# A change to a kernel

A Trainium2 kernel in raw Bass. Each change is traced through the code before it is run; then its result is given, and at the end why.

## The inputs

The reference program's inputs, by name, type and shape:

~~~text
x: float32 [8, 100, 256]
ctx_1024: float32 [8, 361, 256]
L0_xattn_Wq: float32 [256, 256]
L0_xattn_bq: float32 [256]
L0_xattn_Wk: float32 [256, 256]
L0_xattn_bk: float32 [256]
L0_xattn_Wv: float32 [256, 256]
L0_xattn_bv: float32 [256]
L0_xattn_Wp: float32 [256, 256]
L0_xattn_bp: float32 [256]
L0_ffn_ln_gamma: float32 [256]
L0_ffn_ln_beta: float32 [256]
L0_ffn_router_w: float32 [8, 256]
L0_ffn_gate_up_w: float32 [8, 1536, 256]
L0_ffn_down_w: float32 [8, 256, 768]
L0_ffn_shared_gate_up_w: float32 [512, 256]
L0_ffn_shared_down_w: float32 [256, 256]
L1_xattn_W: float32 [256, 256]
L1_xattn_b: float32 [256]
L1_ffn_router_w: float32 [8, 256]
L1_ffn_w1: float32 [8, 256, 1024]
L1_ffn_b1: float32 [8, 1024]
L1_ffn_w2: float32 [8, 1024, 256]
L1_ffn_b2: float32 [8, 256]
~~~

## The kernel

This version passes the check below. Parts that the changes do not touch are left out, as marked.

~~~python
import math
from collections import namedtuple
from contextlib import ExitStack
import numpy as np
import concourse.bass as bass
from concourse import mybir
NB, TOK, C = 8, 100, 256
KEYS = 361
HEADS = 16
HD = C // HEADS
KC = 2
P = 128
NE = 8
KCH = 3
KR = -(-KEYS // KCH)
KLAST = KEYS - (KCH - 1) * KR
FF0 = 768
FFS = 256
GU = 2 * FF0
FC0 = FF0 // P
PARTS = 3
GUP = GU // PARTS
EW = KC * GU + FC0 * C
TOPK = 2
ROWS0 = P // 2
EDGES0 = NB * TOK // ROWS0
TILES = (TOPK * NB * TOK + NE * (ROWS0 - 1)) // ROWS0
STEPS = TILES // 2
SLOTS = TILES * ROWS0
FF1 = 1024
FC1 = FF1 // P
HU = P // 2
NG = C // HU
HG = HU // HD
KV = HU + HG
NT = NB * TOK
HT = NT // 2
LOGITS0 = (7, NG * KV)
LOGITS1 = (3, C)
SHARED_BANKS = (3, 5, 4, 4, 3, 5, 4, 7)
WB = 4
PAY = 2 * C
PIECES = NB
PW = 2 * TOK
PIECE_BANKS = (0, 1, 2, 6)
WARM = 16
EPS = 1e-5
NEVER = -1e30
LONE = NB - 2
MOMENTS = 3
BANK = 512
CAP = math.ceil(1.5 * NB * TOK / NE)
HALF = CAP // 2
CONST = [("ident", P), ("minus_half", 1), ("headmask", KC * KV), ("earlier", P), ("ones", P), ("expert_m", NB * NE),
         ("tile_edge", NE * (TILES // 2)), ("tile_no", TILES), ("halves_first", TILES), ("count", HALF), ("edges0", EDGES0),
         ("edges1", 2), ("token", NB)]
CONST_EARLY = P + 1 + KC * KV
CONST_AT = {}
_at = 0
for _n, _w in CONST:
    CONST_AT[_n] = (_at, _w)
    _at += _w
CONST_W = _at
def constants():
    c = {n: np.zeros((P, w), np.float32) for n, w in CONST}
    c["ident"][:] = np.eye(P)
    part_head = np.arange(P) // HD
    for g in range(KC):
        c["headmask"][:, g * KV:g * KV + HU] = part_head[:, None] % HG == part_head[None, :HU]
        c["headmask"][:, g * KV + HU:(g + 1) * KV] = part_head[:, None] % HG == np.arange(HG)[None, :]
    t = np.arange(P)
    c["earlier"][:] = (t[:, None] < t[None, :]) & (t[None, :] < TOK) & (t[:, None] < TOK)
    c["ones"][:] = 1.0
    c["expert_m"][:] = np.tile(np.arange(NE) - NE, NB)
    c["tile_edge"][:] = np.tile(ROWS0 * np.arange(TILES // 2), NE)
# ... lines 76 to 83 left out
def after(eng, sem, n):
    if isinstance(n, int) and n <= 0:
        return
    eng.wait_ge(sem, n)
Beat = namedtuple("Beat", "n half pair")
def beat(j, k):
    return Beat(2 * j + k, k % 2, j + k // 2)
SEMS = """
# ... lines 92 to 98 left out
zero_pad
logits_done centred exponentials routing_step gap gap_exp hots_ready rank_done rank_copied
onehots_ready ids_done index_ready tile_off slots_ready
sh_up_done sh_silu sh_hid sh_down_done x1s_ready
# ... lines 103 to 105 left out
x2_ready moments3 rstd3 xn3_ready xn3_transposed xn3T_ready
cn_done cn_ready qk_done qkT_ready score_done score_max neg_max p_ready p_recip p_transposed pT_ready
pc_done pcT_ready out1_done x_plus_b x3_ready moments4 rstd4 xn4_made xn4_transposed xn4T_ready
w_0 w_1 w_2 w_3 gathered_0 gathered_1 gathered_2 gathered_3 gathered_4 gathered_5 gathered_6 gathered_7 xe_transposed xeT_ready up1_done gelu_done down1_done yT_ready yT_transposed
y1_ready y1_even y1_odd x3_stored
""".split()
Sems = namedtuple("Sems", SEMS)
def two_layers(nc, x_d, ctx_d, proj_w_d, bias_d, rows_d, routers_d, shared_w_d, experts_d, wx_d, bx_d,
               w1_d, b1_d, w2_d, b2_d, consts_d, out_d):
    f32, u32, i32 = mybir.dt.float32, mybir.dt.uint32, mybir.dt.int32
    ACT, ALU, AX = mybir.ActivationFunctionType, mybir.AluOpType, mybir.AxisListType
    ds = bass.ds
    ctx = ExitStack()
    with ctx:
        def sb(name, cols, dt=f32, rows=P):
            return ctx.enter_context(nc.sbuf_tensor(name, [rows, cols], dt))
        s = Sems(*[ctx.enter_context(nc.semaphore(n)) for n in SEMS])
        xg_dram = nc.dram_tensor("rows_of_layer0", (NT, C), f32, kind="Internal").ap()
        yg_dram = nc.dram_tensor("results_by_slot0", (SLOTS, C), f32, kind="Internal").ap()
        xe_dram = nc.dram_tensor("rows_of_layer1", (NT, PAY), f32, kind="Internal").ap()
        out_rows = out_d.rearrange("n t c -> (n t) c")
        wres = sb("wres", NE * EW)
        YG = NB
        LATE = 2
        class Region:
            def __init__(self, lo, hi, over=wres):
                self.at, self.hi, self.over = lo, hi, over
            def take(self, cols, rows=P):
                ap = self.over[0:rows, self.at:self.at + cols]
                self.at += cols
                assert self.at <= self.hi
                return ap
# ... lines 138 to 165 left out
        consts = sb("consts", CONST_W)
        def const(name, rows=P):
            at, w = CONST_AT[name]
            return consts[0:rows, at:at + w]
        x_sb = sb("x_sb", NB * C, rows=TOK)
        routers = sb("routers", 2 * KC * NE)
        b1 = sb("b1", NE * FC1)
        b2 = sb("b2", NE * KC)
        bx = sb("bx", KC)
        others = ExitStack()
        def other(name, cols, rows=P):
            return others.enter_context(nc.sbuf_tensor(name, [rows, cols], f32))
# ... lines 178 to 183 left out
        CH = PARTS * KC + FC0 // 2
# ... lines 185 to 218 left out
        xbp = rs.take(C, TOK)
        n2 = rs.take(C, TOK)
        kq_m = sb("kq_m", 4 * HEADS, rows=KR)
        kq_s = sb("kq_s", 4 * HEADS, rows=KR)
        q_r = sb("q_r", HEADS, rows=TOK)
        den = sb("den", NG * HG, rows=TOK)
        bn0 = sb("bn0", 6 * NB, rows=TOK)
        mv0 = sb("mv0", 2 * NB, rows=TOK)
        ve0 = sb("ve0", NB, rows=TOK)
        rstd0 = sb("rstd0", NB, rows=TOK)
        shift0 = sb("shift0", NB, rows=TOK)
        bn = {i: sb(f"bn{i}", 6, rows=TOK) for i in (1, 3, 4)}
        mv = {i: sb(f"mv{i}", 2, rows=TOK) for i in (1, 3, 4)}
        ve = {i: sb(f"ve{i}", 1, rows=TOK) for i in (1, 3, 4)}
        rstd = {i: sb(f"rstd{i}", 1, rows=TOK) for i in (1, 3, 4)}
        p_max = sb("p_max", 1, rows=TOK)
        p_neg = sb("p_neg", 1, rows=TOK)
        p_sum = [sb(f"p_sum{i}", 1, rows=TOK) for i in range(2)]
        p_rec = [sb(f"p_rec{i}", 1, rows=TOK) for i in range(2)]
        be = {n: sb("rt_" + n, NB * NE, rows=TOK) for n in "cent exp eq eqm masked half".split()}
        hot12 = sb("hot12", TOPK * NB * NE, rows=TOK)
        be["hot1"], be["hot2"] = hot12[:, 0:NB * NE], hot12[:, NB * NE:]
        tb = {n: sb("rt_" + n, NB, rows=TOK) for n in "max sum rec idx top2 gap second pgap egap gden g1 g2 pos halfno".split()}
        pairs = {n: sb("rt_" + n, TOPK * NB, rows=TOK) for n in "rank tile place tilen".split()}
        PAD = NB // 2
        sums = [sb(f"choices{w}", (PAD + NB + 2) * NE, rows=TOK) for w in (1, 2, 4, 8)]
        def blocks(w, first, n):
            return sums[w][:, first * NE:(first + n) * NE]
        hots = blocks(0, PAD + 1, NB + 1)
        table_cell = sb("table_cell", 1, rows=1)
        over_edge = sb("over_edge", NE * (TILES // 2))
        edge_scan = sb("edge_scan", NE * (TILES // 2) + 1)
        index0 = sb("index0", STEPS, u32)
        tile_cmp = sb("tile_cmp", TILES * NE, rows=1)
        tile_expert = sb("tile_expert", TILES, rows=1)
        tile_off = sb("tile_off", TILES, i32, rows=1)
        slots0 = sb("slots0", TOPK * NB, u32, rows=TOK)
        tokens = sb("tokens", 2 * NE, u32, rows=HALF)
        slot_w = sb("slot_w", 2 * NE, rows=HALF)
        psum = ctx.enter_context(nc.psum_tensor("psum", [P, 8 * BANK], f32))
        def bank(n, cols=BANK, rows=P, at=0):
            return psum[0:rows, n * BANK + at:n * BANK + at + cols]
        ident = const("ident")
        def split(ap, n):
            return ap.rearrange("p (n m) -> p n m", n=n)
        def each(ap, m):
            return ap.unsqueeze(2).to_broadcast([ap.shape[0], ap.shape[1], m])
        def gu_part(off, k, j):
            return wres[:, ds(off + (k * GU + j * GUP), GUP)]
        def dn_part(off, m):
            return wres[:, ds(off + (KC * GU + m * C), C)]
        def row(t, n, w=C):
            return t[:, ds(n * w, w)]
        def ctx_half(n):
            return (s.ctx_0, s.ctx_1, s.ctx_2)[n % 3]
        def xn4(n):
            return pay[:, n * PAY:n * PAY + C]
        def x3(n):
            return pay[:, n * PAY + C:(n + 1) * PAY]
        def xe_part(e, m, lo, hi):
            return xe[e][:, m * PAY + lo:m * PAY + hi]
        def gathered(e):
            return (s.gathered_0, s.gathered_1, s.gathered_2, s.gathered_3, s.gathered_4, s.gathered_5, s.gathered_6, s.gathered_7)[e]
        def keys_in(n):
            return (s.cx_0, s.cx_1, s.cx_2, s.cx_3)[n % 4]
        def stages(t, n):
            return [t - back if 0 <= t - back < NB else None for back in range(n)]
        def run_tiles(eng, step):
            step(beat(0, 0))
            with eng.Fori(0, STEPS // 2 - 1, 1) as j:
                for k in range(1, 3):
                    step(beat(j, k))
            step(beat(0, STEPS - 1))
        def is_int(b, n):
            return isinstance(b.n, int) and b.n == n
        def step_of(b, by):
            return Beat(b.n + by, (b.half + by) % 2, None)
        def offset(eng, i, upper):
            return eng.value_load(tile_off[0:1, ds(i.n * 2 + upper, 1)], min_val=0, max_val=(NE - 1) * EW)
        def dn_pair(off, q):
            return wres[:, ds(off + (KC * GU + q * GUP), GUP)]
# ... lines 300 to 303 left out
        def _(sp):
            def load_weights(n, sem):
                at = slice(n * KC * C, (n + 1) * KC * C)
                sp.dma_start(proj_w[:, at], proj_w_d[:, at]).then_inc(sem, 16)
            def load_ctx(n):
                sp.dma_start(split(ctxT[n], KC)[:, :, 0:KEYS],
                             ctx_d[n, :, :].rearrange("p (k n) -> p k n", k=KC)).then_inc(ctx_half(n), 16)
# ... lines 311 to 318 left out
            sp.dma_start(x_sb[:, 4 * C:], x_d[:, 4 * C:]).then_inc(s.x_in, 16)
            sp.dma_start(routers[:, :], routers_d).then_inc(s.rows_in, 16)
            sp.dma_start(bx[:, :], bx_d).then_inc(s.rows_in, 16)
            def load_expert(n):
                sp.dma_start(wres[:, n * EW:(n + 1) * EW], experts_d[n, :, :]).then_inc(s.experts_in, 16)
# ... lines 324 to 337 left out
            def load_keys(n):
                after(sp, keys_in(n), 16 * (n // 4))
                sp.dma_start(cT[n], ctx_d[n, :, :]).then_inc(keys_in(n), 16)
            load_keys(0)
            def store_result(i):
                after(sp, s.y_copied, i.n + 1)
                sp.dma_start(yg_dram[ds(i.n * P, P), :], y_sb[i.half][:, :]).then_inc((s.y_even, s.y_odd)[i.half], 16)
# ... lines 345 to 350 left out
            def load_layer1(e):
                sem = (s.w_0, s.w_1, s.w_2, s.w_3)[e % WB]
                sp.dma_start(w1[e % WB], w1_d[e, :, :]).then_inc(sem, 16)
                sp.dma_start(w2[e % WB], w2_d[e, :, :]).then_inc(sem, 16)
# ... lines 355 to 360 left out
            for n in range(NB):
                after(sp, s.x3_ready, n + 1)
                sp.dma_start(out_d[n, :, :], x3(n)).then_inc(s.x3_stored, 16)
                after(sp, s.xn4_made, n + 1)
                sp.dma_start(xe_dram[n * TOK:(n + 1) * TOK, :], pay[:, n * PAY:(n + 1) * PAY]).then_inc(s.rows_stored, 16)
# ... lines 366 to 372 left out
        def _(pool):
            def tt(out, a, b, op):
                return nc.gpsimd.tensor_tensor(out, a, b, op)
            def inverse_deviation(kind, n, steps, rstd_sem):
                after(pool, steps, MOMENTS * (n + 1))
                tt(rstd[kind][:, :], ve[kind][:, :], const("minus_half", TOK), ALU.pow).then_inc(rstd_sem, 1)
            def first_deviations(lo, hi):
                after(pool, s.moments0, 2 * hi + 1 + lo // 2)
                tt(rstd0[:, lo:hi], ve0[:, lo:hi], const("minus_half", TOK).to_broadcast([TOK, hi - lo]), ALU.pow).then_inc(s.rstd0, 1)
            def beat_a(t):
                a, b, c, d = stages(t, 4)
# ... lines 384 to 400 left out
                if a is not None:
                    after(pool, s.kq_max, a + 1)
                    tt(split(kq, 4 * HEADS), split(kq, 4 * HEADS), each(kq_m[:, :], HD), ALU.subtract).then_inc(s.kq_centered, 1)
                if a == 0:
                    first_deviations(2, 4)
# ... lines 406 to 430 left out
            def gather(n):
                for k in range(TOPK):
                    nc.gpsimd.indirect_dma_start(
                        out=yg[n][:, k * C:(k + 1) * C], out_offset=None, in_=yg_dram,
                        in_offset=bass.IndirectOffsetOnAxis(ap=slots0[:, k * NB + n:k * NB + n + 1], axis=0)
                    ).then_inc(gathered(n), 16)
# ... lines 437 to 455 left out
            def gather_rows1(e):
                for m in range(2):
                    nc.gpsimd.indirect_dma_start(
                        out=xe_part(e, m, 0, PAY), out_offset=None, in_=xe_dram,
                        in_offset=bass.IndirectOffsetOnAxis(ap=tokens[:, 2 * e + m:2 * e + m + 1], axis=0),
                        bounds_check=NT - 1, oob_is_err=False).then_inc(gathered(e), 16)
# ... lines 462 to 471 left out
        def _(act):
            def copy(out, in_):
                return nc.scalar.copy(out, in_)
            def load_ctx(n):
                act.dma_start(split(ctxT[n % 3], KC)[:, :, 0:KEYS],
                              ctx_d[n, :, :].rearrange("p (k n) -> p k n", k=KC)).then_inc(ctx_half(n), 16)
# ... lines 478 to 484 left out
            def first_norms(lo, hi):
                after(act, s.shift0, lo // 2)
                for n in range(lo, hi):
                    nc.scalar.activation(row(rows_sb, n), row(x_sb, n), ACT.Identity, bias=shift0[:, n:n + 1],
                                         scale=rstd0[:, n:n + 1]).then_inc(s.xn_ready, 1)
            def transposed_rows(n):
                after(act, s.xn_transposed, n + 1)
                after(act, s.kq_done, n)
                copy(split(xnT, KC)[:, :, 0:TOK], split(bank(4, KC * TOK), KC)).then_inc(s.xnT_ready, 1)
            def gate(i):
                after(act, s.sh_up_done, i + 1)
                after(act, s.sh_hid, i - 3)
                nc.scalar.activation(sh_sg[i % 4], bank(PIECE_BANKS[i % 4], PW), ACT.Silu).then_inc(s.sh_silu, 1)
            def load_table(func):
                nc.scalar.activation(table_cell[:, :], const("minus_half", 1), func)
# ... lines 500 to 536 left out
            def result(i):
                stored = (s.y_even, s.y_odd)[i.half]
                after(act, s.down_done, i.n + 1)
                after(act, stored, 16 * (i.pair + 1))
                copy(y_sb[i.half][:, :], bank(5, C)).then_inc(s.y_copied, 1)
            def upper_down(i):
                off = offset(act, i, 1)
                after(act, s.down_done, i.n)
                for q in range(FC0 // 2):
                    copy(wt[PARTS * KC + q][:, :], dn_pair(off, q)).then_inc(s.wt_dn, 1)
            def tile(i):
                for j in range(PARTS):
                    after(act, s.gu_done, PARTS * i.n + j + 1)
                    if j == 0:
                        after(act, s.h_transposed, 2 * i.n)
                    nc.scalar.activation(h_sb[:, j * C:(j + 1) * C], bank(j, C), ACT.Silu).then_inc(s.silu_done, 1)
                if not is_int(i, 0):
                    result(Beat(i.n - 1, 1 - i.half, i.pair - 1 + i.half))
                    upper_down(i)
                after(act, s.h_transposed, 2 * i.n + 1)
                copy(hT[:, 0:FF0 // 2], bank(3, FF0 // 2)).then_inc(s.hT_first, 1)
# ... lines 558 to 571 left out
            def context_rows(n):
                after(act, s.cn_done, n + 1)
                after(act, s.pc_done, n - 2)
                full = (KCH - 1) * C
                copy(c_nat[n % 3][:, 0:full], bank(2, full, KR))
                copy(c_nat[n % 3][0:KLAST, full:], bank(2, C, KLAST, at=full)).then_inc(s.cn_ready, 1)
            def products_of_weights():
                after(act, s.w_transposed, 1)
                copy(w_nat, bank(0, KC * C)).then_inc(s.wn_ready, 1)
                after(act, s.m_done, 1)
                copy(wxx, bank(1, KC * C))
                copy(bw, bank(6, KC)).then_inc(s.m_ready, 1)
                copy(b_row, bank(6, C, TOK, at=C)).then_inc(s.rows_of_bias, 1)
            def beat_c(t):
                a, b, o, e = stages(t, 4)
                if a is not None:
                    after(act, s.xn3_transposed, a + 1)
                    after(act, s.qk_done, a - 1)
                    copy(xn3T[a % 2], bank(4, KC * TOK)).then_inc(s.xn3T_ready, 1)
                if a is not None:
                    after(act, s.qk_done, a + 1)
                    after(act, s.score_done, a - 1)
                    for g in range(KC):
                        nc.scalar.activation(qkT[a % 2][:, g * TOK:(g + 1) * TOK], bank(5, TOK, at=g * TOK), ACT.Identity,
                                             bias=bw[:, g:g + 1]).then_inc(s.qkT_ready, 1)
                if b is not None:
                    after(act, s.p_transposed, b + 1)
                    after(act, s.pc_done, b)
                    full = (KCH - 1) * TOK
                    copy(pT[:, 0:full], bank(1, full, KR))
                    copy(pT[0:KLAST, full:], bank(1, TOK, KLAST, at=full)).then_inc(s.pT_ready, 1)
                if t + 1 < NB:
                    context_rows(t + 1)
                if e is not None:
                    after(act, s.xn4_transposed, e + 1)
                    copy(split(rowsT[:, :], KC)[:, :, e * TOK:(e + 1) * TOK], split(bank(0, KC * TOK), KC)).then_inc(s.xn4T_ready, 1)
                if b is not None:
                    after(act, s.pc_done, b + 1)
                    after(act, s.out1_done, b)
                    copy(pcT, bank(7, KC * TOK)).then_inc(s.pcT_ready, 1)
                if a is not None:
                    after(act, s.neg_max, a + 1)
                    after(act, s.p_recip, a - 1)
                    after(act, s.p_transposed, a - 1)
                    nc.scalar.activation(p_sb[a % 2][:, 0:KEYS], bank(6, KEYS, TOK), ACT.Exp, bias=p_neg[:, :], scale=1.0 / math.sqrt(C),
                                         accum_out=p_sum[a % 2][:, :]).then_inc(s.p_ready, 1)
# ... lines 618 to 625 left out
            def expert(e):
                for j8 in range(FC1):
                    after(act, s.up1_done, FC1 * e + j8 + 1)
                    after(act, s.down1_done, e)
                    nc.scalar.activation(hidT[:, j8 * CAP:(j8 + 1) * CAP], bank(j8 % 3, CAP), ACT.Gelu,
                                         bias=b1[:, e * FC1 + j8:e * FC1 + j8 + 1]).then_inc(s.gelu_done, 1)
# ... lines 632 to 634 left out
        def _(dve):
            def tt(out, a, b, op):
                return nc.vector.tensor_tensor(out, a, b, op)
            def reduce(out, in_, op):
                return nc.vector.tensor_reduce(out, in_, AX.X, op)
            def moments(kind, n, src, steps, scale=None):
                nc.vector.bn_stats(bn[kind][:, :], src).then_inc(steps, 1)
                dve.wait_ge(steps, MOMENTS * n + 1)
                nc.vector.bn_aggr(mv[kind][:, :], bn[kind][:, :]).then_inc(steps, 1)
                dve.wait_ge(steps, MOMENTS * n + 2)
                if scale is None:
                    nc.vector.tensor_scalar(ve[kind][:, :], mv[kind][:, 1:2], EPS, None, ALU.add).then_inc(steps, 1)
                else:
                    nc.vector.tensor_scalar(ve[kind][:, :], mv[kind][:, 1:2], *scale, ALU.mult, ALU.add).then_inc(steps, 1)
            def normalise(kind, n, out, src, rstd_sem):
                dve.wait_ge(rstd_sem, n + 1)
                return nc.vector.tensor_scalar(out, src, mv[kind][:, 0:1], rstd[kind][:, :], ALU.subtract, ALU.mult)
            def first_moments(lo, hi):
                done = 2 * lo + lo // 2 if lo < 4 else 10
                for n in range(lo, hi):
                    nc.vector.bn_stats(bn0[:, 6 * n:6 * (n + 1)], row(x_sb, n)).then_inc(s.moments0, 1)
                dve.wait_ge(s.moments0, done + hi - lo)
                for n in range(lo, hi):
                    nc.vector.bn_aggr(mv0[:, 2 * n:2 * (n + 1)], bn0[:, 6 * n:6 * (n + 1)]).then_inc(s.moments0, 1)
                dve.wait_ge(s.moments0, done + 2 * (hi - lo))
                nc.vector.tensor_scalar(ve0[:, lo:hi], split(mv0[:, :], NB)[:, lo:hi, 1], EPS, None, ALU.add).then_inc(s.moments0, 1)
            def first_norms(lo, hi):
                dve.wait_ge(s.rstd0, 1 + lo // 2)
                if lo > 0:
                    nc.vector.scalar_tensor_tensor(shift0[:, lo:hi], split(mv0[:, :], NB)[:, lo:hi, 0], -1.0, rstd0[:, lo:hi],
                                                   ALU.mult, ALU.mult).then_inc(s.shift0, 1)
                    return
                for n in range(lo, hi):
                    nc.vector.tensor_scalar(row(rows_sb, n), row(x_sb, n), mv0[:, 2 * n:2 * n + 1], rstd0[:, n:n + 1],
                                            ALU.subtract, ALU.mult).then_inc(s.xn_ready, 1)
            for t in ctxT:
                nc.vector.memset(split(t, KC)[:, :, KEYS:KCH * KR], 0.0).then_inc(s.zero_pad, 1)
# ... lines 672 to 681 left out
            def shared_hidden(i):
                p, g = i // KC, i % KC
                after(dve, s.sh_silu, i + 1)
                tt(sh_hT[:, g * NT + p * PW:g * NT + (p + 1) * PW], sh_sg[i % 4], bank(PIECE_BANKS[i % 4], PW, at=C), ALU.mult).then_inc(s.sh_hid, 1)
            def shared_sum(n):
                after(dve, s.sh_down_done, 4 if n == 2 else n + 1)
                tt(row(x_sb, n), bank(SHARED_BANKS[n], C, TOK, at=C if n == 3 else 0), row(x_sb, n), ALU.add).then_inc(s.x1s_ready, 1)
            def beat_a(t):
                a, b, c, d = stages(t, 4)
# ... lines 691 to 718 left out
                if d is not None:
# ... lines 720 to 722 left out
                    else:
                        nc.vector.scalar_tensor_tensor(n2, row(x_sb, d), mv[1][:, 0:1], rows4[0:TOK, 2 * C:3 * C],
                                                       ALU.subtract, ALU.mult).then_inc(s.n2_ready, 1)
                        after(dve, s.rstd1, d + 1)
                        dve.wait_ge(s.n2_ready, d + 1)
# ... lines 728 to 758 left out
            def then(ins):
                steps[0] += 1
                ins.then_inc(s.routing_step, 1)
                dve.wait_ge(s.routing_step, steps[0])
            def by_token(n):
                return split(be[n][:, :], NB)
            expert_m = split(const("expert_m", TOK), NB)
            def first_largest(src, top, hot):
                then(reduce(tb[top][:, :], src, ALU.max))
                then(tt(by_token("eq"), src, each(tb[top][:, :], NE), ALU.is_equal))
                then(tt(by_token("eqm"), by_token("eq"), expert_m, ALU.mult))
                then(reduce(tb["idx"][:, :], by_token("eqm"), ALU.min))
                then(tt(hot, expert_m, each(tb["idx"][:, :], NE), ALU.is_equal))
            def by_batch(ap):
                return split(ap, NB)
            def below_top(logits):
                tt(by_token("cent"), by_batch(logits), each(tb["max"][:, :], NE), ALU.subtract).then_inc(s.centred, 1)
            def share_of_top(layer):
                after(dve, s.exponentials, layer + 1)
                then(reduce(tb["sum"][:, :], by_token("exp"), ALU.add))
                then(nc.vector.reciprocal(tb["rec"][:, :], tb["sum"][:, :]))
            def sum_batches():
                for w in range(3):
                    last = tt(blocks(w + 1, PAD, NB + 1), blocks(w, PAD, NB + 1), blocks(w, PAD - (1 << w), NB + 1), ALU.add)
                    if w < 2:
                        then(last)
                return last
# ... lines 786 to 792 left out
            below_top(logits0)
            tt(tb["gap"][:, :], tb["top2"][:, :], tb["max"][:, :], ALU.subtract).then_inc(s.gap, 1)
            for i in range(2, 4):
                shared_hidden(i)
            def by_choice(ap):
                return split(ap, TOPK * NB)
            rank, tile, place, tilen = [pairs[n][:, :] for n in ("rank", "tile", "place", "tilen")]
            after(dve, s.rank_done, 1)
            then(tt(split(pick12, TOPK), bank(4, NB * NE, TOK).unsqueeze(1).to_broadcast([TOK, TOPK, NB * NE]), split(hot12[:, :], TOPK), ALU.mult))
            tt(split(over_edge[:, :], NE), each(bank(4, NE, P, at=NB * NE), TILES // 2), split(const("tile_edge"), NE), ALU.is_gt).then_inc(s.rank_copied, 1)
            dve.wait_ge(s.rank_copied, 1)
            then(reduce(rank, by_choice(pick12), ALU.add))
# ... lines 805 to 810 left out
            then(tt(tilen, tilen, tile, ALU.add))
            then(tt(by_choice(tile_hot), each(tilen, TILES), const("halves_first", TOK).unsqueeze(1).to_broadcast([TOK, TOPK * NB, TILES]), ALU.is_equal))
            tt(by_choice(places), each(place, ROWS0), const("count", TOK)[:, 0:ROWS0].unsqueeze(1).to_broadcast([TOK, TOPK * NB, ROWS0]),
               ALU.is_equal).then_inc(s.onehots_ready, 1)
            per_choice = tile_hot.rearrange("p (k n m) -> p k n m", k=TOPK, n=NB)
            tt(per_choice, per_choice, const("token", TOK).unsqueeze(1).unsqueeze(3).to_broadcast([TOK, TOPK, NB, TILES]), ALU.mult).then_inc(s.onehots_ready, 1)
            then(tt(split(tile_cmp[:, :], TILES), each(const("tile_no", 1), NE),
                    tiles_scan[0:1].unsqueeze(1).to_broadcast([1, TILES, NE]), ALU.is_ge))
            then(reduce(tile_expert[:, :], split(tile_cmp[:, :], TILES), ALU.add))
# ... lines 820 to 832 left out
            def next_rows(i):
                after(dve, s.xg_transposed, i.n + 1)
                nc.vector.tensor_copy(xgT[:, :], bank(6, KC * P)).then_inc(s.xgT_ready, 1)
            def upper_gate_up(off, j):
                for k in range(KC):
                    nc.vector.tensor_copy(wt[j * KC + k][:, :], gu_part(off, k, j)).then_inc(s.wt_gu, 1)
            def tile(i):
                if not is_int(i, STEPS - 1):
                    off = offset(dve, step_of(i, 1), 1)
                for j in range(PARTS):
                    after(dve, s.silu_done, PARTS * i.n + j + 1)
                    tt(h_sb[:, j * C:(j + 1) * C], h_sb[:, j * C:(j + 1) * C], bank(j, C, at=C), ALU.mult).then_inc(s.h_ready, 1)
                    if not is_int(i, STEPS - 1):
                        upper_gate_up(off, j)
                if not is_int(i, STEPS - 1):
                    next_rows(step_of(i, 1))
                after(dve, s.h_transposed, 2 * i.n + 2)
                nc.vector.tensor_copy(hT[:, FF0 // 2:], bank(4, FF0 // 2)).then_inc(s.hT_second, 1)
# ... lines 851 to 866 left out
            def combine(n):
                y = yg[n]
                after(dve, gathered(n), 32)
                then(nc.vector.scalar_tensor_tensor(row(x_sb, n), y[:, 0:C], tb["g1"][:, n:n + 1], row(x_sb, n), ALU.mult, ALU.add))
                nc.vector.scalar_tensor_tensor(row(x_sb, n), y[:, C:2 * C], tb["g2"][:, n:n + 1], row(x_sb, n),
                                               ALU.mult, ALU.add).then_inc(s.x2_ready, 1)
                dve.wait_ge(s.x2_ready, n + 1)
                moments(3, n, row(x_sb, n), s.moments3)
            def third_norm(n):
                after(dve, s.xn3_transposed, n)
                normalise(3, n, xn3, row(x_sb, n), s.rstd3).then_inc(s.xn3_ready, 1)
            def beat_c(t):
                a, b, o = stages(t, 3)
                if t + 1 < NB:
                    combine(t + 1)
                if b is not None:
                    after(dve, s.p_ready, b + 1)
                    nc.vector.reciprocal(p_rec[b % 2][:, :], p_sum[b % 2][:, :]).then_inc(s.p_recip, 1)
                if o is not None:
                    after(dve, s.out1_done, o + 1)
                    after(dve, s.x_plus_b, o + 1)
                    dve.wait_ge(s.p_recip, o + 1)
                    nc.vector.scalar_tensor_tensor(x3(o), bank(7, C, TOK, at=C), p_rec[o % 2][:, :], row(x_sb, o),
                                                   ALU.mult, ALU.add).then_inc(s.x3_ready, 1)
                    dve.wait_ge(s.x3_ready, o + 1)
                    moments(4, o, x3(o), s.moments4)
                if t + 1 < NB:
                    third_norm(t + 1)
                if a is not None:
                    after(dve, s.score_done, a + 1)
                    after(dve, s.p_ready, a)
                    reduce(p_max[:, :], bank(6, KEYS, TOK), ALU.max).then_inc(s.score_max, 1)
                    dve.wait_ge(s.score_max, a + 1)
                    nc.vector.tensor_scalar(p_neg[:, :], p_max[:, :], -1.0 / math.sqrt(C), None, ALU.mult).then_inc(s.neg_max, 1)
                if o is not None:
                    normalise(4, o, xn4(o), x3(o), s.rstd4).then_inc(s.xn4_made, 1)
            combine(0)
            third_norm(0)
            for t in range(NB + 2):
                beat_c(t)
            logits1 = bank(LOGITS1[0], NB * NE, TOK, at=LOGITS1[1])
            hot1 = hots[:, 0:NB * NE]
            after(dve, s.logits_done, 2 * NB)
            first_largest(by_batch(logits1), "max", by_batch(hot1))
            sum_batches().then_inc(s.hots_ready, 1)
            below_top(logits1)
            share_of_top(1)
            pos, half = tb["pos"][:, :], tb["halfno"][:, :]
            after(dve, s.rank_done, 2)
            then(tt(pick12[:, 0:NB * NE], hot1, bank(4, NB * NE, TOK), ALU.mult))
            then(reduce(pos, split(pick12[:, 0:NB * NE], NB), ALU.add))
            then(tt(split(be["half"][:, 0:2 * NB], NB), each(pos, 2), const("edges1", TOK).unsqueeze(1).to_broadcast([TOK, NB, 2]), ALU.is_ge))
            then(reduce(half, split(be["half"][:, 0:2 * NB], NB), ALU.add))
            then(nc.vector.scalar_tensor_tensor(pos, half, -float(HALF), pos, ALU.mult, ALU.add))
            then(tt(split(be["half"][:, 0:2 * NB], NB), each(half, 2), const("count", TOK)[:, 0:2].unsqueeze(1).to_broadcast([TOK, NB, 2]), ALU.is_equal))
            then(tt(pick12.rearrange("p (n e m) -> p n e m", n=NB, e=NE), split(hot1, NB).unsqueeze(3).to_broadcast([TOK, NB, NE, 2]),
                    split(be["half"][:, 0:2 * NB], NB).unsqueeze(2).to_broadcast([TOK, NB, NE, 2]), ALU.mult))
            hots1 = slot_hot.rearrange("p (n w h) -> p n w h", n=NB, w=2)
            for w, value in enumerate((const("token", TOK), tb["rec"][:, :])):
                last = tt(hots1[:, :, w], split(pick12, NB), each(value, 2 * NE), ALU.mult)
            last.then_inc(s.onehots_ready, 1)
            tt(split(places1, NB), each(pos, HALF), const("count", TOK).unsqueeze(1).to_broadcast([TOK, NB, HALF]), ALU.is_equal).then_inc(s.onehots_ready, 1)
            after(dve, s.ids_done, 2)
            nc.vector.tensor_scalar(tokens[:, :], bank(7, 2 * NE, HALF), float(NT), None, ALU.add).then_inc(s.index_ready, 1)
            nc.vector.tensor_copy(slot_w[:, :], bank(7, 2 * NE, HALF, at=2 * NE)).then_inc(s.slots_ready, 1)
            def next_rows1(e):
                after(dve, s.xe_transposed, e + 1)
                after(dve, s.up1_done, FC1 * e)
                nc.vector.tensor_copy(xeT, bank(5, KC * CAP)).then_inc(s.xeT_ready, 1)
            def down1(e):
                after(dve, s.down1_done, e + 1)
                after(dve, s.yT_transposed, e)
                for g in range(KC):
                    nc.vector.tensor_scalar(yT[:, g * CAP:(g + 1) * CAP], bank(3 + g, CAP), b2[:, e * KC + g:e * KC + g + 1], None,
                                            ALU.add).then_inc(s.yT_ready, 1)
            def result1(e):
                after(dve, s.yT_transposed, e + 1)
                after(dve, (s.y1_even, s.y1_odd)[e % 2], 32 * (e // 2))
                for m in range(2):
                    nc.vector.scalar_tensor_tensor(y1[e % 2][:, m * C:(m + 1) * C], bank(6, C, HALF, at=m * C),
                                                   slot_w[:, 2 * e + m:2 * e + m + 1], xe_part(e, m, C, PAY), ALU.mult, ALU.add).then_inc(s.y1_ready, 1)
# ... lines 948 to 958 left out
        def _(pe):
            mm, tr = nc.tensor.matmul, nc.tensor.transpose
            def weight(n, k):
                return proj_w[:, (n * KC + k) * C:(n * KC + k + 1) * C]
            def keys(n, k, c):
                return split(ctxT[n % 3], KC)[:, k, c * KR:(c + 1) * KR]
            def transpose_rows(bank_no, src, rows=TOK):
                for g in range(KC):
                    last = tr(bank(bank_no, rows, at=g * rows), src[:, g * P:(g + 1) * P], ident[0:rows, 0:rows])
                return last
            pe.wait_ge(s.zero_pad, 9)
            wide = (PAD + NB + 2) * NE
            for _ in range(WARM):
                mm(bank(0, wide, wide), sums[0][:, :], sums[1][:, :], start=True, stop=True)
            pe.wait_ge(s.wk_in, 16)
            def values(n, c3):
                for k in range(KC):
                    last = mm(bank(2, C, KR, at=c3 * C), keys(n, k, c3), weight(2, k), start=k == 0, stop=k == KC - 1)
                return last
            def logits(which, n, at):
                for k in range(KC):
                    last = mm(bank(at[0], NE, TOK, at=at[1] + n * NE), rowsT[:, k * NT + n * TOK:k * NT + (n + 1) * TOK],
                              routers[:, (which * KC + k) * NE:(which * KC + k + 1) * NE], start=k == 0, stop=k == KC - 1)
                last.then_inc(s.logits_done, 1)
            def first_rows(n):
                after(pe, s.xn_ready, n + 1)
                after(pe, s.nrmT_ready, n - 4)
                transpose_rows(4, row(rows_sb, n)).then_inc(s.xn_transposed, 1)
            def normed_logits(e):
                if e is not None:
                    after(pe, s.attn_scaled, min(e + 3, NB))
                    after(pe, s.nrmT_ready, e + 1)
                    logits(0, e, LOGITS0)
            def attention(b):
                if b is not None:
                    after(pe, s.kvm_ready, b + 1)
                    after(pe, s.qT_ready, b + 1)
                    after(pe, s.attn_scaled, b)
                    for g in range(KC):
                        last = mm(bank(7, 2 * KV, TOK, at=2 * g * KV), qT[:, g * TOK:(g + 1) * TOK], kvm[:, 2 * g * KV:2 * (g + 1) * KV], start=True, stop=True)
                    last.then_inc(s.attn_done, 1)
            def beat_a(t):
                a, b, c, d, e = stages(t, 5)
                if a is not None:
                    after(pe, ctx_half(a), 16 * (a // 3 + 1))
                    after(pe, s.kq_biased, a)
                    for c3 in range(KCH):
                        for k in range(KC):
                            mm(bank(0, C, KR, at=c3 * C), keys(a, k, c3), weight(1, k), start=k == 0, stop=k == KC - 1)
                        if a == 0 and c3 == 1:
                            after(pe, s.consts_in, 16)
# ... lines 1010 to 1087 left out
            def keep_clock(n, bank_no):
                for _ in range(n):
                    mm(bank(bank_no, 2 * P), ident, consts[:, 0:2 * P], start=True, stop=True)
            def shared_down(n):
                after(pe, s.sh_hid, KC * (n // 2 + 1) if n < 4 else PIECES)
                if n == 2:
                    after(pe, s.rank_copied, 1)
                if 4 <= n < 7:
                    after(pe, s.x1s_ready, (1, 2, 4)[n - 4])
                if n == 7:
                    after(pe, s.index_ready, 1)
                for k in range(KC):
                    last = mm(bank(SHARED_BANKS[n], C, TOK, at=C if n == 3 else 0), sh_hT[:, k * NT + n * TOK:k * NT + (n + 1) * TOK],
                              shared_w[:, KC * 2 * FFS + k * C:KC * 2 * FFS + (k + 1) * C], start=k == 0, stop=k == KC - 1)
                last.then_inc(s.sh_down_done, 1)
# ... lines 1103 to 1105 left out
            def ranks(done):
                mm(bank(4, (NB + 1) * NE), const("ones", TOK), blocks(3, PAD, NB + 1), start=True, stop=False)
                last = mm(bank(4, (NB + 1) * NE), const("earlier", TOK), hots, start=False, stop=True)
                last.then_inc(done, 1)
            for i in range(4, 6):
# ... lines 1111 to 1119 left out
            for i in range(TOPK * NB):
                last = mm(bank(7, TILES, ROWS0), places[:, i * ROWS0:(i + 1) * ROWS0], tile_hot[:, i * TILES:(i + 1) * TILES],
                          start=i == 0, stop=i == TOPK * NB - 1)
            last.then_inc(s.ids_done, 1)
# ... lines 1124 to 1127 left out
            def rows_in(i):
                after(pe, (s.xg_even, s.xg_odd)[i.half], 16 * (i.pair + 1))
                after(pe, s.xgT_ready, i.n)
                transpose_rows(6, xg[i.half][:, :], P).then_inc(s.xg_transposed, 1)
            def gate_up(i):
                off = offset(pe, i, 0)
                after(pe, s.xgT_ready, i.n + 1)
                for j in range(PARTS):
                    if not is_int(i, 0):
                        after(pe, s.h_ready, PARTS * (i.n - 1) + j + 1)
                    for k in range(KC):
                        mm(bank(j, rows=ROWS0), xgT[:, k * P:k * P + ROWS0], gu_part(off, k, j), start=k == 0, stop=k == KC - 1)
                        after(pe, s.wt_gu, PARTS * KC * i.n + j * KC + k + 1)
                        last = mm(bank(j)[ROWS0:P], xgT[:, k * P + ROWS0:(k + 1) * P], wt[j * KC + k][:, :], start=k == 0, stop=k == KC - 1)
                    last.then_inc(s.gu_done, 1)
            def down(i):
                off = offset(pe, i, 0)
                after(pe, s.y_copied, i.n)
                after(pe, s.wt_dn, FC0 // 2 * (i.n + 1))
                for m in range(FC0):
                    if m % (FC0 // 2) == 0:
                        after(pe, (s.hT_first, s.hT_second)[m // (FC0 // 2)], i.n + 1)
                    mm(bank(5, C, ROWS0), hT[:, m * P:m * P + ROWS0], dn_part(off, m), start=m == 0, stop=m == FC0 - 1)
                    last = mm(bank(5, C)[ROWS0:P], hT[:, m * P + ROWS0:(m + 1) * P], wt[PARTS * KC + m // 2][:, m % 2 * C:(m % 2 + 1) * C],
                              start=m == 0, stop=m == FC0 - 1)
                last.then_inc(s.down_done, 1)
            def transpose_hidden(i):
                for half in range(2):
                    for m in range(FC0 // 2):
                        k = half * (FC0 // 2) + m
                        after(pe, s.h_ready, PARTS * i.n + k // 2 + 1)
                        last = tr(bank(3 + half, P, at=m * P), h_sb[:, k * P:(k + 1) * P], ident)
                    last.then_inc(s.h_transposed, 1)
            def tile(i):
                gate_up(i)
                if not is_int(i, 0):
                    down(step_of(i, -1))
                if not is_int(i, STEPS - 1):
                    rows_in(Beat(i.n + 1, 1 - i.half, None if i.pair is None else i.pair + i.half))
                transpose_hidden(i)
            after(pe, s.tile_off, 1)
# ... lines 1169 to 1171 left out
            run_tiles(pe, tile)
            down(beat(0, STEPS - 1))
            def context_rows(n):
                after(pe, keys_in(n), 16 * (n // 4 + 1))
                after(pe, s.cn_ready, n)
                for c3 in range(KCH):
                    rows = KR if c3 < KCH - 1 else KLAST
                    for g in range(KC):
                        last = tr(bank(2, P, rows, at=c3 * C + g * P), cT[n][:, g * KEYS + c3 * KR:g * KEYS + c3 * KR + rows], ident)
                last.then_inc(s.cn_done, 1)
            def products_of_weights():
                after(pe, s.wx_in, 16)
                after(pe, s.wide_bias, 1)
                for m in range(KC):
                    for g in range(KC):
                        last = tr(bank(0, P, at=m * C + g * P), wx[:, g * C + m * P:g * C + (m + 1) * P], ident)
                last.then_inc(s.w_transposed, 1)
                keep_clock(2, 7)
                after(pe, s.wn_ready, 1)
                for g in range(KC):
                    for m in range(KC):
                        mm(bank(1, C, at=g * C), w_nat[:, m * C + g * P:m * C + (g + 1) * P], w_nat[:, m * C:(m + 1) * C],
                           start=m == 0, stop=m == KC - 1)
                for g in range(KC):
                    for m in range(KC):
                        mm(bank(6, 1, at=g), w_nat[:, m * C + g * P:m * C + (g + 1) * P], bx[:, m:m + 1], start=m == 0, stop=m == KC - 1)
                for m in range(KC):
                    last = mm(bank(6, P, TOK, at=C + m * P), wide_b[:, m * TOK:(m + 1) * TOK], ident, start=True, stop=True)
                last.then_inc(s.m_done, 1)
                keep_clock(7, 7)
            def beat_c(t):
                a, b, o, e, f = stages(t, 5)
                if a is not None:
                    after(pe, s.xn3_ready, a + 1)
                    after(pe, s.xn3T_ready, a)
                    transpose_rows(4, xn3).then_inc(s.xn3_transposed, 1)
                if f is not None:
                    after(pe, s.cn_ready, min(t + 1, NB))
                    after(pe, s.xn4T_ready, f + 1)
                    logits(1, f, LOGITS1)
                if o is not None:
                    after(pe, s.pcT_ready, o + 1)
                    after(pe, s.x3_ready, o)
                    for k in range(KC):
                        last = mm(bank(7, C, TOK, at=C), pcT[:, k * TOK:(k + 1) * TOK], wx[:, k * C:(k + 1) * C], start=k == 0, stop=k == KC - 1)
                    last.then_inc(s.out1_done, 1)
                if a is not None:
                    after(pe, s.xn3T_ready, a + 1)
                    after(pe, s.qkT_ready, KC * a)
                    if a == 0:
                        after(pe, s.m_ready, 1)
                    for g in range(KC):
                        for k in range(KC):
                            last = mm(bank(5, TOK, at=g * TOK), wxx[:, k * C + g * P:k * C + (g + 1) * P], xn3T[a % 2][:, k * TOK:(k + 1) * TOK],
                                      start=k == 0, stop=k == KC - 1)
                    last.then_inc(s.qk_done, 1)
                if b is not None:
                    after(pe, s.p_ready, b + 1)
                    after(pe, s.pT_ready, b)
                    for c3 in range(KCH):
                        rows = KR if c3 < KCH - 1 else KLAST
                        last = tr(bank(1, TOK, rows, at=c3 * TOK), p_sb[b % 2][:, c3 * KR:c3 * KR + rows], ident[0:TOK, 0:TOK])
                    last.then_inc(s.p_transposed, 1)
                if e is not None:
                    if e == NB - 1:
                        keep_clock(3, 5)
                    after(pe, s.xn4_made, e + 1)
                    after(pe, s.xn4T_ready, e)
                    transpose_rows(0, xn4(e)).then_inc(s.xn4_transposed, 1)
                if t + 1 < NB:
                    context_rows(t + 1)
                if a is not None:
                    after(pe, s.qkT_ready, KC * (a + 1))
                    after(pe, s.p_ready, a)
                    for k in range(KC):
                        last = mm(bank(6, KEYS, TOK), qkT[a % 2][:, k * TOK:(k + 1) * TOK], cT[a][:, k * KEYS:(k + 1) * KEYS],
                                  start=k == 0, stop=k == KC - 1)
                    last.then_inc(s.score_done, 1)
                if b is not None:
                    after(pe, s.pT_ready, b + 1)
                    after(pe, s.cn_ready, b + 1)
                    after(pe, s.x3_ready, b)
                    for g in range(KC):
                        for c3 in range(KCH):
                            rows = KR if c3 < KCH - 1 else KLAST
                            last = mm(bank(7, TOK, at=g * TOK), c_nat[b % 3][0:rows, c3 * C + g * P:c3 * C + (g + 1) * P],
                                      pT[0:rows, c3 * TOK:(c3 + 1) * TOK], start=c3 == 0, stop=c3 == KCH - 1)
                    last.then_inc(s.pc_done, 1)
            context_rows(0)
            products_of_weights()
            after(pe, s.rows_of_bias, 1)
            for t in range(NB + 4):
                beat_c(t)
            keep_clock(4, 5)
            after(pe, s.hots_ready, 2)
            ranks(s.rank_done)
            keep_clock(6, 5)
            after(pe, s.onehots_ready, 4)
            for n in range(NB):
                last = mm(bank(7, 4 * NE, HALF), places1[:, n * HALF:(n + 1) * HALF], slot_hot[:, n * 4 * NE:(n + 1) * 4 * NE],
                          start=n == 0, stop=n == NB - 1)
            last.then_inc(s.ids_done, 1)
            def rows_in1(e):
                after(pe, gathered(e), 64)
                after(pe, s.xeT_ready, e)
                for k in range(KC):
                    for m in range(2):
                        last = tr(bank(5, HALF, at=k * CAP + m * HALF), xe_part(e, m, k * P, (k + 1) * P), ident[0:HALF, 0:HALF])
                last.then_inc(s.xe_transposed, 1)
            def rows_out1(e):
                after(pe, s.yT_ready, KC * (e + 1))
                after(pe, s.y1_ready, 2 * e)
                for m in range(2):
                    for g in range(KC):
                        last = tr(bank(6, P, HALF, at=m * C + g * P), yT[:, g * CAP + m * HALF:g * CAP + (m + 1) * HALF], ident)
                last.then_inc(s.yT_transposed, 1)
            keep_clock(9, 0)
            rows_in1(0)
            for e in range(NE):
                after(pe, (s.w_0, s.w_1, s.w_2, s.w_3)[e % WB], 32 * (e // WB + 1))
                after(pe, s.xeT_ready, e + 1)
                for j8 in range(FC1):
                    after(pe, s.gelu_done, FC1 * e + j8 - 2)
                    for k in range(KC):
                        last = mm(bank(j8 % 3, CAP), w1[e % WB][:, k * FF1 + j8 * P:k * FF1 + (j8 + 1) * P], xeT[:, k * CAP:(k + 1) * CAP],
                                  start=k == 0, stop=k == KC - 1)
                    last.then_inc(s.up1_done, 1)
# ... lines 1299 to 1303 left out
                for j8 in range(FC1):
                    after(pe, s.gelu_done, FC1 * e + j8 + 1)
                    for g in range(KC):
                        last = mm(bank(3 + g, CAP), w2[e % WB][:, j8 * C + g * P:j8 * C + (g + 1) * P], hidT[:, j8 * CAP:(j8 + 1) * CAP],
                                  start=j8 == 0, stop=j8 == FC1 - 1)
                last.then_inc(s.down1_done, 1)
            rows_out1(NE - 1)
def _chunks(w):
    k, n = w.shape
    return w.reshape(k // P, P, n).transpose(1, 0, 2).reshape(P, -1)
def kernel(**inputs):
# ... lines 1315 to 1321 left out
    wide = lambda rows: _np.tile(_np.concatenate([a[n] for n in rows])[None, :], (P, 1))
    arrays = {
# ... lines 1324 to 1327 left out
        "rows": wide(["L0_xattn_bv", "L0_xattn_bp", "L0_ffn_ln_gamma", "L0_ffn_ln_beta"]),
        "routers": _np.concatenate([_chunks(a["L0_ffn_router_w"].T), _chunks(a["L1_ffn_router_w"].T)], axis=1),
        "shared_w": _np.concatenate([_chunks(a["L0_ffn_shared_gate_up_w"].T), _chunks(a["L0_ffn_shared_down_w"].T)], axis=1),
        "experts": _np.concatenate([gu, dn], axis=2),
# ... lines 1332 to 1341 left out
    args = [nc.dram_tensor("in_" + k, v.shape, _mybir.dt.from_np(v.dtype), kind="ExternalInput").ap() for k, v in arrays.items()]
    out = nc.dram_tensor("out_0", (NB, TOK, C), _mybir.dt.float32, kind="ExternalOutput").ap()
# ... lines 1344 to 1347 left out
~~~

## The check

Each version is built for the chip and then run in the instruction-level simulator with its race detector on. The run must end, and the outputs must be finite and agree with the reference within bounds. A version can fail by a data race, a semaphore race, a deadlock, NaN or inf, wrong values, a read of memory that it has not written, or a refusal by the build. The simulator fills memory that was never written with NaN and refuses most reads of bytes that still belong to an earlier tile. The race detector takes semaphore waits and drains, with what follows from them, as order. Queue order serves between TensorE's matmuls and transposes, except in the row-tile case below; on another engine it does not order a compute instruction's write after an earlier compute instruction's read, whatever the distance. It also counts as data races, when nothing orders them, two engines on one PSUM bank and 32-partition quadrant, reads included; two matmuls from different row tiles of one tiling mode into one bank and quadrant; and two Pool instructions in which different Q7 cores both read or both write the same 16 partitions, the cores being counted from each operand's start partition. A wait on an engine's compute instruction covers its earlier compute instructions. Most reads of SBUF or PSUM bytes last written under another tensor's name are refused, padding included.

## Change 1, to the kernel above

~~~diff
--- before.py
+++ after.py
@@ -37,6 +37,7 @@
 HT = NT // 2
 LOGITS0 = (7, NG * KV)
 LOGITS1 = (3, C)
+ROUTER_SUMS = (2, 0)
 SHARED_BANKS = (3, 5, 4, 4, 3, 5, 4, 7)
 WB = 4
 PAY = 2 * C
@@ -246,6 +247,7 @@
             return sums[w][:, first * NE:(first + n) * NE]
         hots = blocks(0, PAD + 1, NB + 1)
         table_cell = sb("table_cell", 1, rows=1)
+        last_logits = sb("last_logits", NE, rows=TOK)
         over_edge = sb("over_edge", NE * (TILES // 2))
         edge_scan = sb("edge_scan", NE * (TILES // 2) + 1)
         index0 = sb("index0", STEPS, u32)
@@ -906,7 +908,11 @@
                 beat_c(t)
             logits1 = bank(LOGITS1[0], NB * NE, TOK, at=LOGITS1[1])
             hot1 = hots[:, 0:NB * NE]
+            last = by_batch(logits1)[:, NB - 1, :]
+            after(dve, s.logits_done, 2 * NB - 1)
+            then(nc.vector.tensor_scalar(last_logits[:, :], bank(ROUTER_SUMS[0], NE, TOK, at=ROUTER_SUMS[1]), mv[4][:, 0:1], rstd[4][:, :], ALU.mult, ALU.mult))
             after(dve, s.logits_done, 2 * NB)
+            then(nc.vector.scalar_tensor_tensor(last, last, rstd[4][:, :], last_logits[:, :], ALU.mult, ALU.subtract))
             first_largest(by_batch(logits1), "max", by_batch(hot1))
             sum_batches().then_inc(s.hots_ready, 1)
             below_top(logits1)
@@ -1199,8 +1205,15 @@
                     last = mm(bank(6, P, TOK, at=C + m * P), wide_b[:, m * TOK:(m + 1) * TOK], ident, start=True, stop=True)
                 last.then_inc(s.m_done, 1)
                 keep_clock(7, 7)
+            def router_sums():
+                for k in range(KC):
+                    mm(bank(ROUTER_SUMS[0], NE, TOK, at=ROUTER_SUMS[1]), const("ones")[:, 0:TOK], routers[:, (KC + k) * NE:(KC + k + 1) * NE],
+                       start=k == 0, stop=k == KC - 1)
             def beat_c(t):
                 a, b, o, e, f = stages(t, 5)
+                if t == NB + 1:
+                    after(pe, s.cn_ready, NB)
+                    router_sums()
                 if a is not None:
                     after(pe, s.xn3_ready, a + 1)
                     after(pe, s.xn3T_ready, a)
@@ -1235,9 +1248,12 @@
                 if e is not None:
                     if e == NB - 1:
                         keep_clock(3, 5)
-                    after(pe, s.xn4_made, e + 1)
+                    if e < NB - 1:
+                        after(pe, s.xn4_made, e + 1)
+                    else:
+                        after(pe, s.x3_ready, NB)
                     after(pe, s.xn4T_ready, e)
-                    transpose_rows(0, xn4(e)).then_inc(s.xn4_transposed, 1)
+                    transpose_rows(0, xn4(e) if e < NB - 1 else x3(e)).then_inc(s.xn4_transposed, 1)
                 if t + 1 < NB:
                     context_rows(t + 1)
                 if a is not None:
~~~

### Trace

1. Hunks in the diff's order.
 - A constant `ROUTER_SUMS = (2, 0)`: PSUM bank 2, column 0.
 - A new SBUF tensor `last_logits`, 8 fp32 columns on 100 rows (32 bytes per partition).
 - DVE tail: a view `last` of bank 3; a wait for `logits_done` at 15; a `tensor_scalar` from bank 2 to `last_logits`; after the wait for 16, an in-place `scalar_tensor_tensor` on `last`. Each goes through `then`, so `routing_step` gains two.
 - PE: a new `router_sums()`, two matmuls into bank 2, columns 0 to 7.
 - PE `beat_c`: at `t == NB + 1` (9), a wait `cn_ready >= 8`, then `router_sums()`.
 - PE `beat_c`, stage e: for e = 7 the wait becomes `x3_ready >= 8` in place of `xn4_made >= 8`, and the transpose source becomes `x3(7)`.

2. Arithmetic. `normalise(4, ...)` forms (x − mean)·rstd, with no gamma in that instruction. So logits of batch 7 should be rstd·(x·W) − mean·rstd·ΣW. After the change `rowsT` for batch 7 holds the transpose of x3, and `logits(1, 7, LOGITS1)` gives x·W. `router_sums` multiplies `const("ones")[:, 0:TOK]` ([128, 100]) by `routers[:, (KC + k) * NE:...]` ([128, 8]) for k = 0, 1. The `logits` helper reads `(which * KC + k) * NE` with which = 1, the same columns. Every output row is therefore ΣW over all 256 channels. The `tensor_scalar` with two mults gives ΣW·mean·rstd, and the second instruction gives last·rstd − that. The identity holds. Rounding differs at the 1e-6 scale; only a near-tie in the top choice could be moved by it.

3. Is `last` the right slice? `by_batch(logits1)` is [100, 8, 8]; `[:, NB - 1, :]` is columns 56 to 63, which `logits` wrote at `at[1] + n * NE` with n = 7. The integer index is the form of `split(mv0[:, :], NB)[:, lo:hi, 1]`. The slice matches.

4. Which statistics are in `mv[4]` and `rstd[4]` when DVE reads them? DVE's loop runs t = 0 to 9. At t = 9, o = 7: `moments(4, 7, ...)` writes `mv[4]` last, and `normalise(4, 7, ...)` waits `rstd4 >= 8` before the loop ends. The bn_aggr write was waited for through `dve.wait_ge(steps, MOMENTS * n + 2)`. So both hold batch 7's values, and the rstd write by Pool is ordered by that semaphore. No ninth statistic is made, so nothing overwrites them.

5. Bank 2 before the new write. The PE's `context_rows(n)` writes it and ACT's `context_rows` reads it by the first of its two copies, the second incrementing `cn_ready`. The last is n = 7, issued by PE at t = 6 and by ACT at t = 6. PE waits `cn_ready >= 8` before `router_sums`; the wait on ACT's later copy covers its earlier one. Already at t = 8, `after(pe, s.cn_ready, min(t + 1, NB))` waits for 8, so the wait cannot introduce a new cycle. Nothing else printed in layer 1 touches bank 2 between t = 9 and the experts.

6. Is the read of bank 2 ordered after the matmuls? `router_sums` carries no increment of its own. PE issues it at t = 9 before that beat's f stage, where f = 5, which is the 14th increment. The 15th comes from `logits(1, 6)` at t = 10. Layer 0 supplies 8 increments through `normed_logits`, and f = 0 to 6 supply 7, so 15 is reached only after f = 6. The Trainium skill states in its PSUM page that matmuls start and complete in program order, so an increment on a later matmul covers the two earlier ones. DVE's wait closes the read.

7. Could PE be in bank 2 while DVE reads it, or later? After f = 6 the PE transposes into bank 0, writes bank 3 for f = 7 and bank 5 for `keep_clock`; then `after(pe, s.hots_ready, 2)`. DVE increments `hots_ready` after `first_largest`, which follows the bank 2 read on the same engine with waits by `then`. The experts' `bank(j8 % 3, CAP)` write to bank 2 comes after that. Different banks until then; closed.

8. Bank 3 in place. DVE waits `logits_done >= 16` before touching `last`, so PE's group for batch 7 is finished. PE then writes banks 5 and 4, and no printed later line has PE in bank 3 until `bank(3 + g, CAP)` in the experts, after `ids_done` and its consumers. ACT touches bank 3 in `beat_c` only by the second copy of `context_rows`, and PE has waited `cn_ready >= 8` before the batch 7 logits. The DVE write is fp32 in PSUM, which is allowed; its tensor inputs are one PSUM (`last`) and one SBUF (`last_logits`), so the Trainium skill's limit of one PSUM tensor input is met. `first_largest` and `below_top` read the bank after `then` has waited for the write.

9. `last_logits`: who writes first? The `tensor_scalar`, over [100, 8], all of it; `then` waits for completion before the second instruction reads it. All operands start at partition 0, so the differing-quadrant case does not arise.

10. The moved wait at e = 7 (t = 10). PE used to wait `xn4_made >= 8`; now `x3_ready >= 8`. `x3_ready` is incremented once per o by the instruction that writes `x3(o)`, so 8 means `x3(7)` is landed. It needs `out1_done >= 8`, which PE issues at t = 9. No cycle. DVE meanwhile reads x3(7) and writes xn4(7), which is the other half of the `pay` row (columns n·512 to n·512 + 255 against the next 256), so PE's read meets no write. Bank 0 is still freed by `after(pe, s.xn4T_ready, e)`, unchanged.

11. Does something rely on PE having waited for xn4_made at 8? The store of `pay` waits `xn4_made` on SP itself. ACT's copy waits `xn4_transposed >= 8`. Layer 1's expert inputs come from `xe_dram`, with xn4(7) still written, so only the router path sees raw x3. PE's next DVE dependency, `hots_ready >= 2`, comes after the normalise on DVE. Whether a left-out later write reuses `pay` is not printed; PE's read of x3(7) precedes the `logits_done` increment that gates the tail, as the xn4(7) read did.

12. `routing_step` gains two. `then` keeps its own count in `steps[0]`, and each wait matches it exactly. No printed line on another engine waits for that semaphore; left-out lines might hold one, but printed cross-engine uses go through named semaphores. Names: `last` in the DVE function is reassigned later in the `hots1` loop, after its use, and `sum_batches` has its own local. No clash.

13. Read-after-write on `rowsT`: batch 7's columns are written by ACT, and `logits(1, 7)` waits `xn4T_ready >= 8` at t = 11. Unchanged. `const("ones")` and `routers` are long loaded by then, and `ranks` still uses the former after this point. The 32 new bytes are small, and the SBUF total cannot be formed.

14. Weighing. No fault followed from any step. The riskiest new access is DVE's read of bank 2, which has no increment of its own; it is closed by `after(dve, s.logits_done, 2 * NB - 1)` together with in-order matmul completion. The remaining doubt lies in unprinted lines and in a router near-tie. The forecast is a pass.

Verdict before the run: it passes the check (chance of passing: 88 in 100).

### Result

The version passed the check.

## Why change 1 passed

A near version failed with a data race:

~~~text
PsumBankConflict: PSUM bank conflict (core 0): PE WRITE(psum) and the earlier DVE READ(psum) both use PSUM bank 3, partitions 0-31, and nothing orders them: the earlier instruction is DVE instruction #510 and engine PE is only synchronized with DVE instructions through #505.
[cut]
~~~

From that version to this one:

~~~diff
--- before.py
+++ after.py
@@ -38,5 +38,5 @@
 LOGITS0 = (7, NG * KV)
 LOGITS1 = (3, C)
-ROUTER_SUMS = (3, C + NB * NE)
+ROUTER_SUMS = (2, 0)
 SHARED_BANKS = (3, 5, 4, 4, 3, 5, 4, 7)
 WB = 4
@@ -1213,4 +1213,5 @@
                 a, b, o, e, f = stages(t, 5)
                 if t == NB + 1:
+                    after(pe, s.cn_ready, NB)
                     router_sums()
                 if a is not None:
~~~

The likeliest break is DVE's early read of the router sums. That read waits only for `after(dve, s.logits_done, 2 * NB - 1)`, that is 15. So PE may at the same moment run `logits(1, 7, LOGITS1)`, which writes bank 3 and brings the 16th increment. What keeps it right is `ROUTER_SUMS = (2, 0)`: the read is in bank 2, and PE writes no bank 2 there until the experts, after `hots_ready`.

The near version had `(3, C + NB * NE)`, columns 320 to 327 of bank 3, beside the logits at 256 to 319. Disjoint columns do not help. The check counts two engines on one bank and 32-partition quadrant, and the Trainium skill's PSUM page says such a collision is a hardware error on any address of that bank and quadrant. The message names a PE write and an earlier DVE read of bank 3. The pair is `logits(1, 7)` and the `last_logits` read: DVE's other printed reads of bank 3 in layer 1 follow the wait for 16. The last DVE semaphore that PE waited on is `x3_ready` at 8, from the write of `x3(7)`; after that write DVE issues `bn_stats`, `bn_aggr`, the `ve` add, the normalise and then this read, five later, which fits #505 and #510.

The added `after(pe, s.cn_ready, NB)` guards bank 2 against ACT's copies, but PE has already waited for 8 at t = 7, in the f stage. Bank 2 without that wait: not run.

The trace in hindsight. The forecast was right. Step 7 decided it: PE is in banks 0, 3 and 5 while DVE reads bank 2, "Different banks until then". Step 6 supplies the count: 8 + 7 = 15 increments, the last from `logits(1, 6)`, after both sum matmuls. Step 5's wait for 8 "at t=8" is met even earlier, at t = 7, since `min(t + 1, NB)` is already 8 with f = 3. Steps 11 and 12 left unprinted uses of `pay` and `routing_step` open, and step 2 guessed the rounding scale and a router near-tie; the pass shows only that none of these broke the check on its inputs; it does not measure the rounding.

To carry over. When a change makes another engine read a PSUM result before the producer's last group, list the banks TensorE still writes after the awaited semaphore count: the result needs a different bank (or quadrant) unless something, such as a semaphore wait, orders those writes after the read, since disjoint columns of one bank still collide.
